# Equivariant graph block: edge attention, then edge convolution, over node tiles

A Trainium2 kernel in raw Bass, and a series of changes to it. Each change is traced through the code, then its result is given.

The kernel walks 416 visits, each pairing one of 392 edge chunks with one of 25 node tiles, twice: a first loop for attention with a running maximum and a second loop for a convolution. Sync loads each visit's data into one of four slots, Pool gathers source rows and builds one-hot matrices, PE multiplies, ACT evaluates functions and copies, and DVE forms products and adds each visit's sum into its node tile. Before, between and after the loops, node phases pass each of the 25 tiles through `row_n`, `TR`, `tr_n` and `DM`. Counting semaphores order the engines: one set per loop (`LA`, `LB`), one set per node phase (`nd`), a chain on `s_dve` for steps inside DVE, and single ones for the setup and the hand-overs between phases.

## The inputs

The reference program's inputs, by name, type and shape:

~~~text
x: float32 [3125, 160]
src: int32 [100000]
dst: int32 [100000]
edge_attr_16: float32 [100000, 16]
edge_attr_4: float32 [100000, 4]
edge_attr_64: float32 [100000, 64]
node_vec1: float32 [3125, 1]
L0_gnn_gamma_s: float32 [64]
L0_gnn_beta_s: float32 [64]
L0_gnn_gamma_v: float32 [32]
L0_gnn_Ws_src: float32 [64, 64]
L0_gnn_Wv_src: float32 [32, 32]
L0_gnn_Ws_dst: float32 [64, 64]
L0_gnn_Wv_dst: float32 [32, 32]
L0_gnn_W_rbf: float32 [16, 224]
L0_gnn_W_alpha: float32 [96, 64]
L0_gnn_alpha_dot: float32 [1, 4, 16]
L0_gnn_Ws_val: float32 [96, 64]
L0_gnn_Wv_val: float32 [128, 32]
L0_gnn_Wg: float32 [64, 32]
L0_gnn_w2_ss: float32 [64]
L0_gnn_w2_sv: float32 [64]
L0_gnn_w2_vs: float32 [32]
L0_gnn_w2_vv0: float32 [32]
L0_gnn_w2_vv1: float32 [32]
L0_gnn_Ws_vlin: float32 [96, 64]
L0_gnn_Wv_vlin: float32 [128, 32]
L0_gnn_Wps: float32 [64, 64]
L0_gnn_Wpv: float32 [32, 32]
L1_gnn_lin1_ws: float32 [64, 64]
L1_gnn_lin1_wv: float32 [32, 32]
L1_gnn_fc_w1: float32 [64, 64]
L1_gnn_fc_w2: float32 [64, 224]
L1_gnn_sc_ws: float32 [64, 96]
L1_gnn_sc_wv: float32 [32, 32]
L1_gnn_lin2_ws: float32 [96, 96]
L1_gnn_lin2_wv: float32 [128, 32]
~~~

## The kernel

This version passes the check below. Parts that the changes do not touch are left out, as marked.

~~~python
from contextlib import ExitStack
import numpy as np
import concourse.bass as bass
from concourse import mybir
F32 = mybir.dt.float32
I32 = mybir.dt.int32
ALU = mybir.AluOpType
ACT = mybir.ActivationFunctionType
AX = mybir.AxisListType
P = 128
N = 3125
NT = -(-N // P)
NP = NT * P
E = 100000
G = 2
CH = G * P
U = 4
NCH = 392
EP = NCH * CH
VS = NCH + NT - 1
S = 64
C = 32
D = S + 3 * C
H = 4
HW = D // H + 1
MW = 96 + 3 * 128
EPS = 1e-5
NEG = -1e30
R2, R3 = 2.0 ** -0.5, 3.0 ** -0.5
assert VS % U == 0 and NCH * CH >= E
def ax(ap, *dims):
    return bass.AP(ap.tensor, ap.offset, [list(ap.ap[0])] + [list(d) for d in dims])
class Chain:
    def __init__(self, eng, sem):
        self.eng, self.sem, self.n = eng, sem, 0
    def add(self, ins):
        self.n += 1
        return ins.then_inc(self.sem, 1)
    def wait(self):
        self.eng.wait_ge(self.sem, self.n)
    def step(self, ins):
        self.add(ins)
        self.wait()
    def restart(self):
        self.wait()
        self.eng.sem_clear(self.sem)
        self.n = 0
class Visit:
    def __init__(self, first, base=None):
        self.first, self.base = first, base
        self.slot = first % U
        self.par = first % 2
    def __add__(self, d):
        return Visit(self.first + d, self.base)
    @property
    def num(self):
        return self.first if self.base is None else self.base + self.first
    def round(self, per):
        if self.base is None:
            return per * (self.first // U + 1)
        return self.base * (per // U) + per * (self.first // U + 1)
    def reused(self):
        return self.base is not None or self.first >= U
def program(nc, a, out):
    ctx = ExitStack()
    with ctx:
        def sb(name, shape, dt=F32):
            return ctx.enter_context(nc.sbuf_tensor(name, shape, dt))
        def ps(name, shape):
            return ctx.enter_context(nc.psum_tensor(name, shape, F32))
        def sem(name):
            return ctx.enter_context(nc.semaphore(name))
        src_tab = nc.dram_tensor("src_tab", [NP, D], F32)
        hid_tab = nc.dram_tensor("hid_tab", [NP, D], F32)
        vis_tab = nc.dram_tensor("vis_tab", [2, U * P], I32)
# ... lines 76 to 105 left out
        X = sb("X", [P, NT, D])
        HN = sb("HN", [P, NT, D])
        TAB = sb("TAB", [P, NT, D])
        SC = sb("SC", [P, NT, 192])
        XN = SC[:, :, :].rearrange("p j f -> p (j f)")[:, 0:NT * D].rearrange("p (j f) -> p j f", j=NT)
        ACC = sb("ACC", [P, NT, MW])
# ... lines 112 to 114 left out
        DT = ACC[:, :, :].rearrange("p j f -> p (j f)")[:, NT * H * HW:NT * (H * HW + D)]\
# ... lines 116 to 137 left out
        SV = sb("SV", [P, G, D + 64])
        M = sb("M", [P, 2, G, MW])
# ... lines 140 to 144 left out
        MT = sb("MT", [P, 4, G, P])
# ... lines 146 to 160 left out
        HX = sb("HX", [P, G, H, HW])
# ... lines 162 to 164 left out
        W = ps("W", [P, G, 512])
        TR = ps("TR", [P, 8, P])
        DM = ps("DM", [P, 512])
        E1 = ps("E1", [P, G, 256])
        HP = ps("HP", [P, 512])
        AG = ps("AG", [P, 512])
        W_1 = TR[:, :, :].rearrange("p a b -> p (a b)").rearrange("p (g f) -> p g f", g=G)
        Wr = [W, W_1]
        s_const = sem("s_const")
        s_zero = sem("s_zero")
        s_w = sem("s_w")
        s_prep = sem("s_prep")
# ... lines 177 to 179 left out
        s_vst = sem("s_vst")
        s_vis = sem("s_vis")
        s_passed = sem("s_passed")
        s_dve = sem("s_dve")
        s_pool = sem("s_pool")
        s_act = sem("s_act")
        s_nrm = [sem(f"s_nrm{i}") for i in range(5)]
        s_sq = sem("s_sq")
        s_tab0 = sem("s_tab0")
        s_tab0d = sem("s_tab0d")
        s_tab1 = sem("s_tab1")
        s_tab1d = sem("s_tab1d")
        s_out = sem("s_out")
        s_outd = sem("s_outd")
        nd = {ph: {k: sem(f"{ph}_{k}") for k in ("row", "tr", "cp", "mm", "ev")} for ph in ("n0", "e0", "n1", "fi")}
        def node_tiles(eng, body):
            body(0, True)
            with eng.Fori(1, NT) as j:
                body(j, False)
        def node_pe(pe, ph, feats, mats):
            s = nd[ph]
            def body(j, first):
                if not first:
                    pe.wait_ge(s["cp"], j)
                pe.wait_ge(s["row"], j + 1)
                for b, (lo, w) in enumerate(feats):
                    ins = nc.tensor.transpose(TR[0:w, b, :], row_n[:, lo:lo + w], ident[:, :])
                ins.then_inc(s["tr"], 1)
                pe.wait_ge(s["cp"], j + 1)
                if not first:
                    pe.wait_ge(s["ev"], j)
                for o, lhs, rhs in mats:
                    ins = nc.tensor.matmul(o, lhs, rhs, start=True, stop=True)
                ins.then_inc(s["mm"], 1)
            node_tiles(pe, body)
        def node_act(act, ph, rows, width):
            def body(j, first):
                if not first:
                    act.wait_ge(nd[ph]["tr"], j)
                nc.scalar.activation(row_n[:, 0:width], rows[:, bass.ds(j, 1), :].rearrange("p a f -> p (a f)"),
                                     ACT.Copy).then_inc(nd[ph]["row"], 1)
            node_tiles(act, body)
        def loop_visits(eng, total, lead, tail, stage):
            for t in range(-lead, U):
                stage(Visit(t), total)
            with eng.Fori(U, total - U, U) as base:
                for u in range(U):
                    stage(Visit(u, base), None)
            for t in range(total - U, total + tail):
                stage(Visit(t), total)
        def inside(v, total):
            return total is None or 0 <= v.first < total
        LA = dict(ld=[sem(f"a_ld{u}") for u in range(U)], ga=[sem(f"a_ga{u}") for u in range(U)],
                  **{k: sem(f"a_{k}") for k in ("cvt", "z", "oh", "oht", "pre", "msg", "dup", "m", "t1", "c1", "e1", "th", "a4", "ab",
                                     "sv2", "dup2", "m2", "mx", "t2", "c2", "h", "d", "ex", "hx", "exs", "sc", "acc")})
        LB = dict(ld=[sem(f"b_ld{u}") for u in range(U)], ga=[sem(f"b_ga{u}") for u in range(U)],
                  **{k: sem(f"b_{k}") for k in ("cvt", "oh", "fc", "hid", "hy", "w", "dup", "m", "sc", "acc")})
        def products(dve, ch, SVt, w_s0, w_sv, w_vs, w_dot, w_cr, Mt, dup_wait):
            nc.vector.tensor_tensor(Mt[:, :, 0:S], SVt[:, :, 0:S], w_s0, ALU.mult)
# ... lines 239 to 255 left out
            return nc.vector.tensor_tensor(Mt[:, :, S:96], tD[:, :, :], tA[:, :, 2], ALU.add)
        def norm(dve, ch, xin, lo, w, groups, mean_over, var_over, centre, s_centred, s_squared, dst, relu):
            cols = slice(lo, lo + w)
            if centre:
# ... lines 260 to 281 left out
        def _(sp):
            n = 0
            def load(dst, src):
                nonlocal n
                sp.dma_start(dst, src).then_inc(s_const, 16)
                n += 1
            def rows(v):
                return v.rearrange("(f a) -> f a", a=1)
# ... lines 290 to 306 left out
            load(w2v[96:128, :], rows(a["w2_vv1"]))
            load(ws_val_t[:, :], a["Ws_val_T"])
            load(wg[:, :], a["Wg"])
            load(adot[:, :], a["adot_rep"])
            load(gam_s[:, :], rows(a["gamma_s"]))
            load(bet_s[:, :], rows(a["beta_s"]))
            load(n0s[:, 0:S], a["Ws_src"])
            load(n0s[:, S:2 * S], a["Ws_dst"])
            load(e0s[:, :], a["Wps"])
            load(n1s[:, 0:96], a["sc_ws"])
            load(n1s[:, 96:160], a["lin1_ws"])
            load(fc1[:, 0:64], a["fc_w1"])
            load(fc1[:, 64:128], a["fc_w1"])
            load(l2s[:, :], a["lin2_ws"])
            load(l2v[:, :], a["lin2_wv"])
            sp.wait_ge(s_zero, 6)
            load(w_edge1[0:64, 0:64], a["fc_w2"][:, 0:64])
            load(w_edge1[0:64, 64:96], a["fc_w2"][:, 128:160])
            for k in range(3):
                rs, b = slice(64 * ((k + 1) % 2), 64 * ((k + 1) % 2) + 64), 96 + P * k
                load(w_edge1[rs, b:b + 64], a["fc_w2"][:, 64:128])
                load(w_edge1[rs, b + 64:b + 128], a["fc_w2"][:, 160:224])
            for k in range(3):
                r, c = slice(C * k, C * k + C), C * k
                load(gam_v[r, :], rows(a["gamma_v"]))
                load(n0v[r, c:c + C], a["Wv_src"])
                load(n0v[r, 96 + c:96 + c + C], a["Wv_dst"])
                load(e0v[r, c:c + C], a["Wpv"])
                load(n1v[r, c:c + C], a["sc_wv"])
                load(n1v[r, 96 + c:96 + c + C], a["lin1_wv"])
                rr, b = slice(16 * (k + 1), 16 * (k + 2)), 96 + P * k
                load(w_edge0[rr, b:b + 64], a["W_rbf"][:, 64:128])
                load(w_edge0[rr, b + 64:b + 128], a["W_rbf"][:, 160:224])
            load(w_edge0[0:16, 0:64], a["W_rbf"][:, 0:64])
            load(w_edge0[0:16, 64:96], a["W_rbf"][:, 128:160])
            n_const[0] = n
            sp.wait_ge(s_tcol, 1)
            with nc.allow_non_contiguous_dma(reason="512 words once"):
                for r in range(2):
                    sp.dma_start(vis_tab.ap()[r, :].rearrange("(c p) -> p c", p=P), tcoli[:, r, :]).then_inc(s_vst, 16)
            sp.wait_ge(s_vst, 32)
            sp.dma_start(vis[:, :, :].rearrange("a r v -> a (r v)"),
                         vis_tab.ap().rearrange("(a r) v -> a (r v)", a=1)).then_inc(s_vis, 16)
            sp.wait_ge(s_vis, 16)
            sp.wait_ge(s_tab0, 1)
            sp.dma_start(src_tab.ap().rearrange("(j p) f -> p j f", p=P), TAB[:, :, :]).then_inc(s_tab0d, 16)
            def visit_loads(v, total, L, free, extra):
                if not inside(v, total):
                    return
                T = sp.value_load(vis[0:1, 0, bass.ds(v.num, 1)], min_val=0, max_val=NCH - 1)
                if v.reused():
                    sp.wait_ge(L[free], v.num - (U - 1))
                s = v.slot
                sp.dma_start(sd[:, s, :], a["sd"][bass.ds(T, 1)].rearrange("t p c -> (t p) c")).then_inc(L["ld"][s], 16)
                sp.dma_start(yed[:, s, :], a["yed"][bass.ds(T, 1)].rearrange("t p c -> (t p) c")).then_inc(L["ld"][s], 16)
                extra(T, s)
            def extra0(T, s):
                row = a["drow"][bass.ds(T, 1), :]
                sp.dma_start(drow[:, s, :], row.to_broadcast([P, CH])).then_inc(LA["ld"][s], 16)
                for k in range(4):
                    yr = a["yT"][k:k + 1, bass.ds(T, 1), :].rearrange("a t e -> a (t e)")
                    sp.dma_start(yrep[16 * k:16 * k + 16, s, 0, :], yr.to_broadcast([16, CH])).then_inc(LA["ld"][s], 16)
                rb = a["rbfT"][:, bass.ds(T, 1), :].rearrange("r t e -> r (t e)")
                for k in range(4):
                    sp.dma_start(rrep[16 * k:16 * k + 16, s, :], rb).then_inc(LA["ld"][s], 16)
            def extra1(T, s):
                for k in range(4):
                    yr = a["yT"][k:k + 1, bass.ds(T, 1), :].rearrange("a t e -> a (t e)")
                    sp.dma_start(yrep[64 * (k % 2):64 * (k % 2) + 64, s, k // 2, :],
                                 yr.to_broadcast([64, CH])).then_inc(LB["ld"][s], 16)
                sp.dma_start(rrep[:, s, :], a["e64T"][:, bass.ds(T, 1), :].rearrange("r t e -> r (t e)"))\
                    .then_inc(LB["ld"][s], 16)
            loop_visits(sp, VS, 0, 0, lambda v, total: visit_loads(v, total, LA, "m2", extra0))
            sp.wait_ge(s_tab1, 1)
            sp.dma_start(hid_tab.ap().rearrange("(j p) f -> p j f", p=P), TAB[:, :, :]).then_inc(s_tab1d, 16)
            loop_visits(sp, VS, 0, 0, lambda v, total: visit_loads(v, total, LB, "sc", extra1))
            sp.wait_ge(s_out, 1)
            sp.dma_start(out.rearrange("(j p) f -> p j f", p=P), X[:, :, :]).then_inc(s_outd, 16)
            sp.wait_ge(s_outd, 16)
            sp.wait_ge(s_tab0d, 16)
            sp.wait_ge(s_tab1d, 16)
        n_loads = n_const[0]
        @block.gpsimd
        def _(pool):
            ch = Chain(pool, s_pool)
            nc.gpsimd.memset(ones[:, :], 1.0)
            for t in (gam_v, n0v, e0v, n1v, w_edge0, w_edge1):
                nc.gpsimd.memset(t[:, :], 0.0).then_inc(s_zero, 1)
            nc.gpsimd.memset(m_run[:, :, :], NEG)
            nc.gpsimd.memset(ACC[:, :, :], 0.0).then_inc(s_prep, 1)
            pool.wait_ge(s_vis, 16)
            pool.wait_ge(s_tab0d, 16)
            def wait(sem, count):
                pool.wait_ge(sem, count)
                pool.sem_inc(s_passed, 1)
            def gathers(v, L, tab, nld):
                s = v.slot
                wait(L["ld"][s], v.round(16 * nld))
                for g in range(G):
                    pool.indirect_dma_start(gat[:, s, g * D:(g + 1) * D], None, tab.ap(),
                                            bass.IndirectOffsetOnAxis(ap=sd[:, s, g:g + 1], axis=0))\
                        .then_inc(L["ga"][s], 16)
            def columns(v, L):
                s = v.slot
                J = pool.value_load(vis[0:1, 1, bass.ds(v.num, 1)], min_val=0, max_val=NT - 1)
                nc.gpsimd.tensor_copy(ncol[:, s, :], nodecon[:, bass.ds(J, 1), :].rearrange("p a f -> p (a f)"))
                nc.gpsimd.tensor_copy(sdf[:, s, :], sd[:, s, G:2 * G]).then_inc(L["cvt"], 1)
                wait(L["cvt"], v.num + 1)
            def one_hot_edges(v):
                s = v.slot
                for g in range(G):
                    ins = nc.gpsimd.tensor_scalar(ohE[:, s, g, :], iota[:, :], sdf[:, s, g:g + 1],
                                                  ncol[:, s, 1:2], ALU.subtract, ALU.is_equal)
                return ins
            def stage0(v, total):
                if not inside(v, total):
                    return
                s = v.slot
                gathers(v, LA, src_tab, 11)
                nc.gpsimd.tensor_tensor(zt[:, s, :], rrep[:, s, :], yrep[0:64, s, 0, :], ALU.mult).then_inc(LA["z"], 1)
                if v.reused():
                    wait(LA["sc"], v.num - (U - 1))
                columns(v, LA)
                nc.gpsimd.tensor_scalar(ohT[:, s, :], drow[:, s, :], ncol[:, s, 0:1], None, ALU.is_equal)\
                    .then_inc(LA["oht"], 1)
                wait(LA["oht"], v.num + 1)
                nc.gpsimd.tensor_scalar(mneg[:, s, :], ohT[:, s, :], 1.0, -NEG, ALU.subtract, ALU.mult)
                one_hot_edges(v).then_inc(LA["oh"], 1)
            loop_visits(pool, VS, 0, 0, stage0)
            pool.wait_ge(s_nrm[0], 1)
            nc.gpsimd.memset(ACC[:, :, :], 0.0).then_inc(s_prep, 1)
            pool.wait_ge(s_tab1d, 16)
            def stage1(v, total):
                if not inside(v, total):
                    return
                gathers(v, LB, hid_tab, 7)
                if v.reused():
                    wait(LB["sc"], v.num - (U - 1))
                columns(v, LB)
                one_hot_edges(v).then_inc(LB["oh"], 1)
            loop_visits(pool, VS, 0, 0, stage1)
        @block.tensor
        def _(pe):
            pe.wait_ge(s_const, 16 * n_loads)
            nc.tensor.matmul(DM[0:96, 0:C], ws_val_t[:, :], wg[:, :], start=True, stop=True).then_inc(s_wsg, 1)
            pe.wait_ge(s_bnd, 1)
            pe.wait_ge(s_prep, 1)
            nc.tensor.matmul(E1[:, :, :].rearrange("p g f -> p (g f)")[:, 0:NCH], ones[:, :], lastf[:, :],
                             start=True, stop=True).then_inc(s_wsg, 1)
            pe.wait_ge(s_nrm[1], 1)
            node_pe(pe, "n0", [(S, 96), (0, S)], [
                (ax(DM[:, 0:1], (D, 2), (1, S)), tr_n[0:S, 1, :], n0s[:, :].rearrange("p (a f) -> p a f", a=2)),
                (ax(DM[:, S:S + 1], (D, 2), (1, 96)), tr_n[0:96, 0, :], n0v[:, :].rearrange("p (a f) -> p a f", a=2))])
            def pre0(v, total):
# ... lines 461 to 463 left out
                J = pe.value_load(vis[0:1, 1, bass.ds(v.num, 1)], min_val=0, max_val=NT - 1)
# ... lines 465 to 475 left out
            def turn(Mt, sem_done):
                for b, (lo, w) in enumerate([(0, 96)] + [(96 + P * k, P) for k in range(3)]):
                    for g in range(G):
                        ins = nc.tensor.transpose(TR[0:w, b * G + g, :], Mt[:, g, lo:lo + w], ident[:, :])
                ins.then_inc(sem_done, 1)
# ... lines 481 to 497 left out
            def ab(v, total):
                if not inside(v, total):
                    return
                pe.wait_ge(LA["a4"], v.num + 1)
                if total is None or v.first + 1 < total:
                    pe.wait_ge(LA["c1"], v.num + 2)
                for h in range(H):
                    for g in range(G):
                        ins = nc.tensor.transpose(TR[:, h * G + g, :], ax(a4[:, v.slot, g, h:h + 1], (0, P)), ident[:, :])
                ins.then_inc(LA["ab"], 1)
# ... lines 508 to 526 left out
            def sc0(v, total):
                if not inside(v, total):
                    return
                pe.wait_ge(LA["hx"], v.num + 1)
                pe.wait_ge(LA["exs"], v.num + 1)
                if v.base is not None or v.first >= 1:
                    pe.wait_ge(LA["acc"], v.num)
                for g in range(G):
                    ins = nc.tensor.matmul(AG[:, 0:H * HW], ohE[:, v.slot, g, :],
                                           HX[:, g].rearrange("p h f -> p (h f)"), start=(g == 0), stop=(g == G - 1))
                ins.then_inc(LA["sc"], 1)
            def stage0(t, total):
                t2(t + -2, total)
                f2(t, total)
                sc0(t + -2, total)
                pre0(t + 1, total)
                ab(t + -1, total)
            pe.wait_ge(s_prep, 3)
            pe.wait_ge(s_tab0, 1)
            pe.wait_ge(s_vis, 16)
            loop_visits(pe, VS, 1, 2, stage0)
            pe.wait_ge(s_nrm[0], 1)
            node_pe(pe, "e0", [(S, 96), (0, S)], [
                (DM[:, 0:S], tr_n[0:S, 1, :], e0s[:, :]), (DM[:, S:D], tr_n[0:96, 0, :], e0v[:, :])])
            pe.wait_ge(s_nrm[2], 1)
            node_pe(pe, "n1", [(S, 96), (0, S)], [
                (DM[:, 0:160], tr_n[0:S, 1, :], n1s[:, :]), (DM[:, 160:352], tr_n[0:96, 0, :], n1v[:, :])])
            def fc(v, total):
                if not inside(v, total):
                    return
                pe.wait_ge(LB["ld"][v.slot], v.round(16 * 7))
                if v.base is not None or v.first >= 1:
                    pe.wait_ge(LB["hid"], v.num)
                nc.tensor.matmul(DM[:, 0:CH], fc1[:, :], rrep[:, v.slot, :], start=True, stop=True).then_inc(LB["fc"], 1)
            def w1(v, total):
                if not inside(v, total):
                    return
                pe.wait_ge(LB["hy"], v.num + 1)
                if v.base is not None or v.first >= 2:
                    pe.wait_ge(LB["m"], v.num - 1)
                for g in range(G):
                    for kk, (lo, w) in enumerate(((0, 96 + P), (96 + P, 2 * P))):
                        ins = nc.tensor.matmul(Wr[v.par][:, g, lo:lo + w], hidy[:, v.par, kk, g * P:(g + 1) * P],
                                               w_edge1[:, lo:lo + w], start=True, stop=True)
                ins.then_inc(LB["w"], 1)
            def sc1(v, total):
                if not inside(v, total):
                    return
                pe.wait_ge(LB["oh"], v.num + 1)
                pe.wait_ge(LB["m"], v.num + 1)
                if v.base is not None or v.first >= 1:
                    pe.wait_ge(LB["acc"], v.num)
                for g in range(G):
                    ins = nc.tensor.matmul(AG[:, 0:MW], ohE[:, v.slot, g, :], M[:, v.par, g, :],
                                           start=(g == 0), stop=(g == G - 1))
                ins.then_inc(LB["sc"], 1)
            def stage1(t, total):
                w1(t + 1, total)
                fc(t + 3, total)
                sc1(t, total)
            pe.wait_ge(s_tab1, 1)
            loop_visits(pe, VS, 3, 0, stage1)
            pe.wait_ge(s_nrm[3], 1)
            node_pe(pe, "fi", [(0, 96)] + [(96 + P * k, P) for k in range(3)], [
                (DM[:, 0:96], tr_n[0:96, 0, :], l2s[:, :])] + [
                (DM[:, 96 + C * k:96 + C * (k + 1)], tr_n[:, 1 + k, :], l2v[:, :]) for k in range(3)])
        @block.scalar
        def _(act):
            def root(i):
                act.wait_ge(s_nc[i], 1)
                nc.scalar.activation(st[:, 0, :], st[:, 4, :], ACT.Sqrt).then_inc(s_ns[i], 1)
            for i in range(3):
                root(i)
            act.wait_ge(s_nrm[1], 1)
            node_act(act, "n0", XN, D)
            def dup(v, total, L, wait_name, src, sem_done):
                if not inside(v, total):
                    return
                act.wait_ge(L[wait_name], v.num + 1)
                nc.scalar.activation(src[:, :, D:D + 64], src[:, :, S:S + 64], ACT.Copy).then_inc(L[sem_done], 1)
            def copies(v, total, turned, dst, sem_done, freed):
                if not inside(v, total):
                    return
                act.wait_ge(LA[turned], v.num + 1)
                if v.base is not None or v.first >= 1:
                    act.wait_ge(LA[freed], v.num)
                nc.scalar.activation(dst[0:96, 0].rearrange("p g e -> p (g e)"),
                                     TR[0:96, 0:G, :].rearrange("p g e -> p (g e)"), ACT.Copy)
                nc.scalar.activation(dst[:, 1:4].rearrange("p k g e -> p (k g e)"),
                                     TR[:, G:4 * G, :].rearrange("p a e -> p (a e)"), ACT.Copy).then_inc(LA[sem_done], 1)
            def tanh(v, total):
                if not inside(v, total):
                    return
                act.wait_ge(LA["e1"], v.num + 1)
                if v.base is not None or v.first >= 2:
                    act.wait_ge(LA["sv2"], v.num - 1)
                nc.scalar.activation(th[:, v.par], E1[:, :, 64:160], ACT.Tanh, scale=0.5).then_inc(LA["th"], 1)
            def exps(v, total):
                if not inside(v, total):
                    return
                act.wait_ge(LA["d"], v.num + 1)
                if v.base is not None or v.first >= 1:
                    act.wait_ge(LA["hx"], v.num)
                    act.wait_ge(LA["sc"], v.num)
                nc.scalar.activation(cor[:, v.slot, :], mdf[:, v.slot, :], ACT.Exp)
                nc.scalar.activation(ex[:, :], ad[:, :], ACT.Exp).then_inc(LA["ex"], 1)
                act.wait_ge(LA["ex"], v.num + 1)
                nc.scalar.activation(HX[:, :, :, HW - 1].rearrange("p g h -> p (g h)") if False else
                                     ax(HX[:, 0, 0, HW - 1:HW], (HW, G * H)), ex[:, :], ACT.Copy)\
                    .then_inc(LA["exs"], 1)
            def stage0(t, total):
                dup(t, total, LA, "msg", SV, "dup")
                copies(t + -2, total, "t2", MT2, "c2", "h")
                exps(t + -2, total)
                copies(t, total, "t1", MT, "c1", "e1")
                tanh(t, total)
                dup(t + -1, total, LA, "sv2", SV2, "dup2")
            loop_visits(act, VS, 0, 2, stage0)
            act.wait_ge(s_nrm[0], 1)
            node_act(act, "e0", XN, D)
            root(3)
            act.wait_ge(s_nrm[2], 1)
            node_act(act, "n1", HN, D)
            def stage1(t, total):
                v = t + 3
                if inside(v, total):
                    act.wait_ge(LB["fc"], v.num + 1)
                    if v.base is not None or v.first >= 2:
                        act.wait_ge(LB["hy"], v.num - 1)
                    nc.scalar.activation(hid[:, v.par, :], DM[:, 0:CH], ACT.Silu, scale=0.125).then_inc(LB["hid"], 1)
                v = t
                if inside(v, total):
                    act.wait_ge(LB["ga"][v.slot], v.round(16 * G))
                    if v.base is not None or v.first >= 1:
                        act.wait_ge(LB["m"], v.num)
                    gv = gat[:, v.slot, :].rearrange("p (g f) -> p g f", g=G)
                    nc.scalar.activation(SV[:, :, 0:D], gv, ACT.Copy)
                    nc.scalar.activation(SV[:, :, D:D + 64], gv[:, :, S:S + 64], ACT.Copy).then_inc(LB["dup"], 1)
            loop_visits(act, VS, 3, 0, stage1)
            act.wait_ge(s_nrm[3], 1)
            node_act(act, "fi", ACC, MW)
            act.wait_ge(s_nrm[4], 1)
            nc.scalar.activation(TAB[:, :, 0:64], SC[:, :, 0:64], ACT.Silu)
            nc.scalar.activation(TAB[:, :, 64:96], SC[:, :, 64:96], ACT.Sigmoid).then_inc(s_sq, 1)
        @block.vector
        def _(dve):
            ch = Chain(dve, s_dve)
            TT, TS = nc.vector.tensor_tensor, nc.vector.tensor_scalar
# ... lines 675 to 678 left out
            ws = 1.0 / (8.0 * 4.0)
            for lo, dims, f in ((0, [(1, 96)], ws), (96, [(P, 3), (1, 64)], ws), (160, [(P, 3), (1, C)], ws * R3),
                                (192, [(P, 3), (1, C)], ws * R2)):
                v = ax(w_edge1[:, lo:lo + 1], *dims)
                TS(v, v, f, None, ALU.mult)
            TS(w2s[64:96, :], w2s[64:96, :], R3, None, ALU.mult)
# ... lines 685 to 690 left out
            ch.step(nc.vector.tensor_copy(lastf[:, :], last[:, :]))
            TT(lastf[:, :], lastf[:, :], tplus[:, :], ALU.add).then_inc(s_bnd, 1)
            dve.wait_ge(s_wsg, 2)
            ch.step(nc.vector.tensor_copy(bound[:, :], E1[:, :, :].rearrange("p g f -> p (g f)")[:, 0:NCH]))
            for c in range(U):
                ch.step(TS(cmpv[:, :], bound[:, :], vcol[:, c:c + 1], None, ALU.is_le))
                ch.step(nc.vector.tensor_reduce(tcol[:, 0, c:c + 1], cmpv[:, :], AX.X, ALU.add))
            ch.step(TT(tcol[:, 1, :], vcol[:, :], tcol[:, 0, :], ALU.subtract))
            nc.vector.tensor_copy(tcoli[:, :, :], tcol[:, :, :]).then_inc(s_tcol, 1)
            norm(dve, ch, X, 0, D, 1, D, D, True, s_nc[0], s_ns[0], HN, True)
            norm(dve, ch, HN, 0, S, 1, S, S, True, s_nc[1], s_ns[1], XN, False)
            norm(dve, ch, HN, S, 96, 1, C, C, False, s_nc[2], s_ns[2], XN, False)
            dve.sem_inc(s_nrm[1], 1)
            def node_dve(ph, evac, out_done, copy_out):
                s = nd[ph]
                def body(j, first):
                    dve.wait_ge(s["tr"], j + 1)
                    copy_out().then_inc(s["cp"], 1)
                    dve.wait_ge(s["mm"], j + 1)
                    evac(j).then_inc(s["ev"], 1)
                node_tiles(dve, body)
            def scaled_copy():
                TS(tr_n[0:S, 1, :], TR[0:S, 1, :], gam_s[:, 0:1], bet_s[:, 0:1], ALU.mult, ALU.add)
                return TS(tr_n[0:96, 0, :], TR[0:96, 0, :], gam_v[:, 0:1], None, ALU.mult)
            def plain_copy():
                nc.vector.tensor_copy(tr_n[0:S, 1, :], TR[0:S, 1, :])
                return nc.vector.tensor_copy(tr_n[0:96, 0, :], TR[0:96, 0, :])
            def tile_of(t, j):
                return t[:, bass.ds(j, 1)].rearrange("p a f -> p (a f)")
            def evac_n0(j):
                nc.vector.tensor_copy(tile_of(TAB, j), DM[:, 0:D])
                return nc.vector.tensor_copy(tile_of(DT, j), DM[:, D:2 * D])
            dve.wait_ge(s_prep, 1)
            node_dve("n0", evac_n0, None, scaled_copy)
            dve.wait_ge(nd["n0"]["ev"], NT)
            dve.sem_inc(s_tab0, 1)
            dve.sem_inc(s_prep, 2)
            ch.wait()
            dve.wait_ge(s_vis, 16)
            def a_part(v, total):
# ... lines 731 to 741 left out
                products(dve, ch, SV, W[:, :, 0:S],
# ... lines 743 to 745 left out
                         lambda g: ax(W[:, g, 192:193], (P, 3), (1, C)),
                         M[:, 0], lambda: dve.wait_ge(LA["dup"], v.num + 1)).then_inc(LA["m"], 1)
            def hx_part(v, total):
                if not inside(v, total):
                    return
                s = v.slot
                dve.wait_ge(LA["h"], v.num + 1)
                ch.step(TT(ad[:, :], a4[:, s].rearrange("p g h -> p (g h)"), HP[:, G * D:G * D + G * H], ALU.subtract))
                TS(ad[:, :], ad[:, :], 0.0, None, ALU.min).then_inc(LA["d"], 1)
                dve.wait_ge(LA["ex"], v.num + 1)
                if v.base is not None or v.first >= 1:
                    dve.wait_ge(LA["sc"], v.num)
                TT(ax(HX[:, 0, 0, 0:1], (HW, G * H), (1, D // H)), ax(HP[:, 0:1], (D // H, G * H), (1, D // H)),
                   ax(ex[:, 0:1], (1, G * H), (0, D // H)), ALU.mult).then_inc(LA["hx"], 1)
# ... lines 760 to 776 left out
            def acc_part(v, total):
                if not inside(v, total):
                    return
                J = dve.value_load(vis[0:1, 1, bass.ds(v.num, 1)], min_val=0, max_val=NT - 1)
                tj = accA[:, bass.ds(J, 1), :].rearrange("p a f -> p (a f)")
                if v.base is not None or v.first >= 1:
                    dve.wait_ge(LA["acc"], v.num)
                ch.step(TT(atmp[:, :, :], tj.rearrange("p (h f) -> p h f", h=H),
                           ax(cor[:, v.slot, 0:1], (1, H), (0, HW)), ALU.mult))
                dve.wait_ge(LA["sc"], v.num + 1)
                TT(tj, atmp[:, :, :].rearrange("p h f -> p (h f)"), AG[:, 0:H * HW], ALU.add).then_inc(LA["acc"], 1)
            def m2_part(v, total):
# ... lines 789 to 794 left out
                products(dve, ch, SV2, ax(y[:, 0, 0:1], (4, G), (0, S)),
# ... lines 796 to 798 left out
                         lambda g: ax(y[:, g, 1:2], (1, 3), (0, C)),
                         M2, lambda: dve.wait_ge(LA["dup2"], v.num + 1)).then_inc(LA["m2"], 1)
            def mx_part(v, total):
                if not inside(v, total):
                    return
                s = v.slot
                J = dve.value_load(vis[0:1, 1, bass.ds(v.num, 1)], min_val=0, max_val=NT - 1)
# ... lines 806 to 814 left out
            def stage0(t, total):
                ch.restart()
                a_part(t, total)
                hx_part(t + -2, total)
                b1_part(t + -1, total)
                acc_part(t + -2, total)
                m2_part(t + -1, total)
                mx_part(t + -1, total)
            loop_visits(dve, VS, 0, 2, stage0)
            ch.restart()
            dve.wait_ge(LA["acc"], VS)
            aj = accA.rearrange("p j (h f) -> p j h f", h=H)
            den = XN[:, :, 0:H]
# ... lines 828 to 841 left out
            def evac_e0(j):
                return TT(tile_of(X, j), tile_of(X, j), DM[:, 0:D], ALU.add)
            node_dve("e0", evac_e0, None, plain_copy)
            dve.wait_ge(nd["e0"]["ev"], NT)
            norm(dve, ch, X, 0, D, 1, D, D, True, s_nc[3], s_ns[3], HN, True)
            dve.sem_inc(s_nrm[2], 1)
            def evac_n1(j):
                nc.vector.tensor_copy(tile_of(SC, j)[:, 0:96], DM[:, 0:96])
                nc.vector.tensor_copy(tile_of(SC, j)[:, 96:192], DM[:, 160:256])
                nc.vector.tensor_copy(tile_of(TAB, j)[:, 0:S], DM[:, 96:160])
                return nc.vector.tensor_copy(tile_of(TAB, j)[:, S:D], DM[:, 256:352])
            node_dve("n1", evac_n1, None, plain_copy)
            dve.wait_ge(nd["n1"]["ev"], NT)
            cs, cv = S ** -0.5, C ** -0.5
            ch.step(TT(TAB[:, :, :], TAB[:, :, :], ax(attr[:, 0:1], (1, NT), (0, D)), ALU.mult))
# ... lines 857 to 860 left out
            def hy(v, total):
                if not inside(v, total):
                    return
                dve.wait_ge(LB["hid"], v.num + 1)
                if v.base is not None or v.first >= 2:
                    dve.wait_ge(LB["w"], v.num - 1)
                for kk in range(2):
                    ins = TT(hidy[:, v.par, kk, :], hid[:, v.par, :], yrep[:, v.slot, kk, :], ALU.mult)
                ins.then_inc(LB["hy"], 1)
            def m_part(v, total):
# ... lines 871 to 874 left out
                if v.base is not None or v.first >= 2:
                    dve.wait_ge(LB["sc"], v.num - 1)
                w = Wr[v.par]
                products(dve, ch, SV, w[:, :, 0:S],
# ... lines 879 to 881 left out
                         lambda g: ax(w[:, g, 192:193], (P, 3), (1, C)),
                         M[:, v.par], lambda: None).then_inc(LB["m"], 1)
            def acc1(v, total):
                if not inside(v, total):
                    return
                J = dve.value_load(vis[0:1, 1, bass.ds(v.num, 1)], min_val=0, max_val=NT - 1)
                dve.wait_ge(LB["sc"], v.num + 1)
                if v.base is not None or v.first >= 1:
                    dve.wait_ge(LB["acc"], v.num)
                TT(tile_of(ACC, J), tile_of(ACC, J), AG[:, 0:MW], ALU.add).then_inc(LB["acc"], 1)
            def stage1(t, total):
                ch.restart()
                m_part(t, total)
                hy(t + 2, total)
                acc1(t + -1, total)
            loop_visits(dve, VS, 2, 1, stage1)
            ch.restart()
            dve.wait_ge(LB["acc"], VS)
            TS(SC[:, :, 0:96], SC[:, :, 0:96], cs, None, ALU.mult)
            ch.step(TS(SC[:, :, 96:192], SC[:, :, 96:192], cv, None, ALU.mult))
            dve.sem_inc(s_nrm[3], 1)
            def four_copies():
                nc.vector.tensor_copy(tr_n[0:96, 0, :], TR[0:96, 0, :])
                return nc.vector.tensor_copy(tr_n[:, 1:4, :], TR[:, 1:4, :])
            def evac_fi(j):
                TS(o_n[:, 0:96], DM[:, 0:96], 96.0 ** -0.5, None, ALU.mult)
                ch.add(TS(o_n[:, 96:192], DM[:, 96:192], 128.0 ** -0.5, None, ALU.mult))
                ch.wait()
                ins = TT(tile_of(SC, j), tile_of(SC, j), o_n[:, :], ALU.add)
                return ins
            s = nd["fi"]
            def body(j, first):
                ch.restart()
                dve.wait_ge(s["tr"], j + 1)
                four_copies().then_inc(s["cp"], 1)
                dve.wait_ge(s["mm"], j + 1)
                if not first:
                    dve.wait_ge(s["ev"], j)
                evac_fi(j).then_inc(s["ev"], 1)
            node_tiles(dve, body)
            dve.wait_ge(s["ev"], NT)
            ch.restart()
            ch.step(TT(SC[:, :, :], SC[:, :, :], ax(attr[:, 0:1], (1, NT), (0, 192)), ALU.mult))
            dve.wait_ge(s_tab1d, 16)
            dve.sem_inc(s_nrm[4], 1)
            dve.wait_ge(s_sq, 1)
            for k in range(3):
                ins = TT(SC[:, :, 96 + C * k:96 + C * (k + 1)], SC[:, :, 96 + C * k:96 + C * (k + 1)],
                         TAB[:, :, 64:96], ALU.mult)
            ch.step(ins)
            TT(X[:, :, 0:S], X[:, :, 0:S], TAB[:, :, 0:S], ALU.add)
            ch.step(TT(X[:, :, S:D], X[:, :, S:D], SC[:, :, 96:192], ALU.add))
            dve.sem_inc(s_out, 1)
def _columns():
    return np.concatenate([np.arange(S)] + [S + 3 * np.arange(C) + k for k in range(3)])
def kernel(**inputs):
    import concourse.bacc as bacc
    from concourse.bass_utils import run_bass_kernel_spmd
    g = {k: np.ascontiguousarray(v) for k, v in inputs.items()}
    perm = _columns()
    def chunks(v, pad):
        full = np.full((EP,) + v.shape[1:], pad, v.dtype)
        full[:E] = v
        return full
# ... lines 946 to 975 left out
    aps = {k: nc.dram_tensor("in_" + k, v.shape, mybir.dt.from_np(v.dtype), kind="ExternalInput").ap()
           for k, v in arr.items()}
    out = nc.dram_tensor("out_x", (NP, D), F32, kind="ExternalOutput").ap()
# ... lines 979 to 985 left out
~~~

## The check

Each version is built for the chip and then run in the instruction-level simulator with its race detector on. The run must end, and the outputs must be finite and agree with the reference within bounds. A version can fail by a data race (a PSUM bank conflict among them), a semaphore race, a deadlock, NaN or inf, wrong values, a read of memory that it has not written, or a refusal by the build. The simulator fills memory that was never written with NaN and refuses most reads of bytes that still belong to an earlier tile.

## Change 1, to the kernel above

~~~diff
--- before.py
+++ after.py
@@ -192,33 +192,26 @@
         s_out = sem("s_out")
         s_outd = sem("s_outd")
         nd = {ph: {k: sem(f"{ph}_{k}") for k in ("row", "tr", "cp", "mm", "ev")} for ph in ("n0", "e0", "n1", "fi")}
-        def node_tiles(eng, body):
-            body(0, True)
-            with eng.Fori(1, NT) as j:
-                body(j, False)
         def node_pe(pe, ph, feats, mats):
             s = nd[ph]
-            def body(j, first):
-                if not first:
-                    pe.wait_ge(s["cp"], j)
+            def body(j):
+                pe.wait_ge(s["cp"], j)
                 pe.wait_ge(s["row"], j + 1)
                 for b, (lo, w) in enumerate(feats):
                     ins = nc.tensor.transpose(TR[0:w, b, :], row_n[:, lo:lo + w], ident[:, :])
                 ins.then_inc(s["tr"], 1)
                 pe.wait_ge(s["cp"], j + 1)
-                if not first:
-                    pe.wait_ge(s["ev"], j)
+                pe.wait_ge(s["ev"], j)
                 for o, lhs, rhs in mats:
                     ins = nc.tensor.matmul(o, lhs, rhs, start=True, stop=True)
                 ins.then_inc(s["mm"], 1)
-            node_tiles(pe, body)
+            with pe.Fori(0, NT) as j:
+                body(j)
         def node_act(act, ph, rows, width):
-            def body(j, first):
-                if not first:
-                    act.wait_ge(nd[ph]["tr"], j)
+            with act.Fori(0, NT) as j:
+                act.wait_ge(nd[ph]["tr"], j)
                 nc.scalar.activation(row_n[:, 0:width], rows[:, bass.ds(j, 1), :].rearrange("p a f -> p (a f)"),
                                      ACT.Copy).then_inc(nd[ph]["row"], 1)
-            node_tiles(act, body)
         def loop_visits(eng, total, lead, tail, stage):
             for t in range(-lead, U):
                 stage(Visit(t), total)
@@ -703,12 +696,11 @@
             dve.sem_inc(s_nrm[1], 1)
             def node_dve(ph, evac, out_done, copy_out):
                 s = nd[ph]
-                def body(j, first):
+                with dve.Fori(0, NT) as j:
                     dve.wait_ge(s["tr"], j + 1)
                     copy_out().then_inc(s["cp"], 1)
                     dve.wait_ge(s["mm"], j + 1)
                     evac(j).then_inc(s["ev"], 1)
-                node_tiles(dve, body)
             def scaled_copy():
                 TS(tr_n[0:S, 1, :], TR[0:S, 1, :], gam_s[:, 0:1], bet_s[:, 0:1], ALU.mult, ALU.add)
                 return TS(tr_n[0:96, 0, :], TR[0:96, 0, :], gam_v[:, 0:1], None, ALU.mult)
@@ -910,15 +902,14 @@
                 ins = TT(tile_of(SC, j), tile_of(SC, j), o_n[:, :], ALU.add)
                 return ins
             s = nd["fi"]
-            def body(j, first):
+            with dve.Fori(0, NT) as j:
                 ch.restart()
                 dve.wait_ge(s["tr"], j + 1)
                 four_copies().then_inc(s["cp"], 1)
                 dve.wait_ge(s["mm"], j + 1)
-                if not first:
+                if True:
                     dve.wait_ge(s["ev"], j)
                 evac_fi(j).then_inc(s["ev"], 1)
-            node_tiles(dve, body)
             dve.wait_ge(s["ev"], NT)
             ch.restart()
             ch.step(TT(SC[:, :, :], SC[:, :, :], ax(attr[:, 0:1], (1, NT), (0, 192)), ALU.mult))
~~~

The change replaces the peeled first tile and `Fori(1, NT)` with one `Fori(0, NT)` in every node phase, so waits that tile 0 skipped now run with `j` equal to zero. Two things are to be checked: whether each wait on `cp`, `ev` and `tr` is already satisfied at tile 0, and whether the count that `ch.restart()` fixes inside the `fi` loop matches `s_dve` on every iteration.

Each phase owns its `row`, `tr`, `cp`, `mm` and `ev`, which start at 0. At tile 0 ACT's wait on `tr`, PE's waits on `cp` and `ev` and, in `fi`, DVE's wait on `ev` ask for 0 and pass. Then ACT posts `row` 1, PE's transposes `tr` 1, DVE's copies `cp` 1, PE's matmuls `mm` 1 and `evac` posts `ev` 1. At tile `j` the same waits ask for all `j` earlier tiles, so `row_n`, `TR` and `DM` are free before they are refilled. The 25 trips equal the former 1 + 24, so `dve.wait_ge(nd["n0"]["ev"], NT)` gets its count.

The `fi` body is traced once, so `ch.restart()` fixes the `n` it finds. Before the loop a restart sets 0 and `ch.step(TS(SC[:, :, 96:192], SC[:, :, 96:192], cv, None, ALU.mult))` leaves `n` and `s_dve` at 1. In the body the restart waits for 1 and clears, and the one `ch.add` in `evac_fi` makes 1 again. Trip 0 enters with 1, every later trip enters with 1, and the restart after the loop also asks for 1.

Verdict: it passes the check.

Result: the version passed the check.

## Change 2, on top of change 1

~~~diff
--- before.py
+++ after.py
@@ -312,13 +312,15 @@
             load(fc1[:, 64:128], a["fc_w1"])
             load(l2s[:, :], a["lin2_ws"])
             load(l2v[:, :], a["lin2_wv"])
-            sp.wait_ge(s_zero, 6)
-            load(w_edge1[0:64, 0:64], a["fc_w2"][:, 0:64])
-            load(w_edge1[0:64, 64:96], a["fc_w2"][:, 128:160])
-            for k in range(3):
-                rs, b = slice(64 * ((k + 1) % 2), 64 * ((k + 1) % 2) + 64), 96 + P * k
-                load(w_edge1[rs, b:b + 64], a["fc_w2"][:, 64:128])
-                load(w_edge1[rs, b + 64:b + 128], a["fc_w2"][:, 160:224])
+            for half in range(2):
+                rs = slice(64 * half, 64 * half + 64)
+                load(w_edge1[rs, 0:64], a["fc_w2"][:, 0:64])
+                load(w_edge1[rs, 64:96], a["fc_w2"][:, 128:160])
+                for k in range(3):
+                    b = 96 + P * k
+                    load(w_edge1[rs, b:b + 64], a["fc_w2"][:, 64:128])
+                    load(w_edge1[rs, b + 64:b + 128], a["fc_w2"][:, 160:224])
+            sp.wait_ge(s_zero, 5)
             for k in range(3):
                 r, c = slice(C * k, C * k + C), C * k
                 load(gam_v[r, :], rows(a["gamma_v"]))
@@ -372,7 +374,7 @@
             loop_visits(sp, VS, 0, 0, lambda v, total: visit_loads(v, total, LA, "m2", extra0))
             sp.wait_ge(s_tab1, 1)
             sp.dma_start(hid_tab.ap().rearrange("(j p) f -> p j f", p=P), TAB[:, :, :]).then_inc(s_tab1d, 16)
-            loop_visits(sp, VS, 0, 0, lambda v, total: visit_loads(v, total, LB, "sc", extra1))
+            loop_visits(sp, VS, 0, 0, lambda v, total: visit_loads(v, total, LB, "m", extra1))
             sp.wait_ge(s_out, 1)
             sp.dma_start(out.rearrange("(j p) f -> p j f", p=P), X[:, :, :]).then_inc(s_outd, 16)
             sp.wait_ge(s_outd, 16)
@@ -383,7 +385,7 @@
         def _(pool):
             ch = Chain(pool, s_pool)
             nc.gpsimd.memset(ones[:, :], 1.0)
-            for t in (gam_v, n0v, e0v, n1v, w_edge0, w_edge1):
+            for t in (gam_v, n0v, e0v, n1v, w_edge0):
                 nc.gpsimd.memset(t[:, :], 0.0).then_inc(s_zero, 1)
             nc.gpsimd.memset(m_run[:, :, :], NEG)
             nc.gpsimd.memset(ACC[:, :, :], 0.0).then_inc(s_prep, 1)
@@ -558,9 +560,11 @@
                 if v.base is not None or v.first >= 2:
                     pe.wait_ge(LB["m"], v.num - 1)
                 for g in range(G):
-                    for kk, (lo, w) in enumerate(((0, 96 + P), (96 + P, 2 * P))):
-                        ins = nc.tensor.matmul(Wr[v.par][:, g, lo:lo + w], hidy[:, v.par, kk, g * P:(g + 1) * P],
-                                               w_edge1[:, lo:lo + w], start=True, stop=True)
+                    for k in range(4):
+                        r = slice(64 * (k % 2), 64 * (k % 2) + 64)
+                        lo, w = (0, 96) if k == 0 else (96 + P * (k - 1), P)
+                        ins = nc.tensor.matmul(Wr[v.par][:, g, lo:lo + w], hidy[r, v.par, k // 2, g * P:(g + 1) * P],
+                                               w_edge1[r, lo:lo + w], start=True, stop=True)
                 ins.then_inc(LB["w"], 1)
             def sc1(v, total):
                 if not inside(v, total):
~~~

The change fills both halves of `w_edge1` with weights, drops its memset, splits the matmuls in `w1` into 64-row pieces, and gates second-loop loads on `m`. Two things are to be checked: whether each piece pairs the right rows of `hidy` and `w_edge1` and covers `Wr`, and whether `LB["m"]` implies that every reader of a slot, `columns` on `sd` included, has finished.

`yrep` holds component `k` in rows `64 * (k % 2)` at index `k // 2`, and `hy` carries that layout into `hidy`. The pieces use the same rows and index, with columns 0:96, 96:224, 224:352 and 352:480, so pairing and cover are right: 480 is `MW`. The start rows are another matter. For one `g`, piece 0 starts at partition 0 and piece 1 at partition 64, two row tiles, and both write all 128 partitions of `Wr[v.par][:, g, ...]`. One `g` is 512 fp32, exactly one bank.

The Trainium skill's TensorE page says matmuls in distinct row groups run concurrently, and its PSUM page says different row tiles may not access one bank at the same time and that software must order them. Between the two pieces stands no wait, so visit 0 already collides in `W`.

`LB["m"]` is a second fault: `columns` reads `sd` and feeds `sc1`, not `m`. The first refill needs `m` at 1, which is posted from the `w` that these matmuls fill, so the collision is met first.

Verdict: it fails with a data race.

Result: the version failed with a data race.

~~~text
PsumBankConflict: PSUM bank conflict (core 0): PE WRITE(W) and the earlier PE WRITE(W) both use PSUM bank 0, partitions 0-31, and nothing orders them: the earlier instruction is PE instruction #20273 and engine PE is only synchronized with PE instructions through #20271. PSUM collision: two Tensor Engine matmuls from different row tiles (stationary operands at SBUF partitions 0 and 64, tiling mode 64x128) write the same PSUM bank quadrant (partitions 0-127 and 0-127) without ordering. The PE array runs different row tiles of one tiling mode concurrently; on trn2 this is NRT error 1004 (PSUM_COLLISION) at 4 or more fp32 columns per matmul and silently wrong sums at 1-2 columns. Order the two with a semaphore wait, or put them on different banks. (neuron-cc's scheduler fences such pairs, in a pass concourse does not run; Tile serializes the accesses to each PSUM bank.)
[cut]
~~~

## Change 3, on top of change 1

~~~diff
--- before.py
+++ after.py
@@ -312,13 +312,15 @@
             load(fc1[:, 64:128], a["fc_w1"])
             load(l2s[:, :], a["lin2_ws"])
             load(l2v[:, :], a["lin2_wv"])
-            sp.wait_ge(s_zero, 6)
-            load(w_edge1[0:64, 0:64], a["fc_w2"][:, 0:64])
-            load(w_edge1[0:64, 64:96], a["fc_w2"][:, 128:160])
-            for k in range(3):
-                rs, b = slice(64 * ((k + 1) % 2), 64 * ((k + 1) % 2) + 64), 96 + P * k
-                load(w_edge1[rs, b:b + 64], a["fc_w2"][:, 64:128])
-                load(w_edge1[rs, b + 64:b + 128], a["fc_w2"][:, 160:224])
+            for half in range(2):
+                rs = slice(64 * half, 64 * half + 64)
+                load(w_edge1[rs, 0:64], a["fc_w2"][:, 0:64])
+                load(w_edge1[rs, 64:96], a["fc_w2"][:, 128:160])
+                for k in range(3):
+                    b = 96 + P * k
+                    load(w_edge1[rs, b:b + 64], a["fc_w2"][:, 64:128])
+                    load(w_edge1[rs, b + 64:b + 128], a["fc_w2"][:, 160:224])
+            sp.wait_ge(s_zero, 5)
             for k in range(3):
                 r, c = slice(C * k, C * k + C), C * k
                 load(gam_v[r, :], rows(a["gamma_v"]))
@@ -372,7 +374,7 @@
             loop_visits(sp, VS, 0, 0, lambda v, total: visit_loads(v, total, LA, "m2", extra0))
             sp.wait_ge(s_tab1, 1)
             sp.dma_start(hid_tab.ap().rearrange("(j p) f -> p j f", p=P), TAB[:, :, :]).then_inc(s_tab1d, 16)
-            loop_visits(sp, VS, 0, 0, lambda v, total: visit_loads(v, total, LB, "sc", extra1))
+            loop_visits(sp, VS, 0, 0, lambda v, total: visit_loads(v, total, LB, "m", extra1))
             sp.wait_ge(s_out, 1)
             sp.dma_start(out.rearrange("(j p) f -> p j f", p=P), X[:, :, :]).then_inc(s_outd, 16)
             sp.wait_ge(s_outd, 16)
@@ -558,9 +560,11 @@
                 if v.base is not None or v.first >= 2:
                     pe.wait_ge(LB["m"], v.num - 1)
                 for g in range(G):
-                    for kk, (lo, w) in enumerate(((0, 96 + P), (96 + P, 2 * P))):
-                        ins = nc.tensor.matmul(Wr[v.par][:, g, lo:lo + w], hidy[:, v.par, kk, g * P:(g + 1) * P],
-                                               w_edge1[:, lo:lo + w], start=True, stop=True)
+                    for k in range(4):
+                        r = slice(64 * (k % 2), 64 * (k % 2) + 64)
+                        lo, w = (0, 96) if k == 0 else (96 + P * (k - 1), P)
+                        ins = nc.tensor.matmul(Wr[v.par][:, g, lo:lo + w], hidy[r, v.par, k // 2, g * P:(g + 1) * P],
+                                               w_edge1[r, lo:lo + w], start=True, stop=True)
                 ins.then_inc(LB["w"], 1)
             def sc1(v, total):
                 if not inside(v, total):
~~~

The change loads weights into both halves of `w_edge1` ahead of a wait on `s_zero` lowered to 5, splits the matmuls in `w1` into 64-row pieces, and gates second-loop loads on `m`. Two things are to be checked: whether `LB["m"]` implies that every reader of a slot has finished, and whether the loads into `w_edge1` are ordered against every other write to it, Pool's memsets included.

`columns` on Pool reads `sd[:, s, G:2 * G]`, and its result reaches `sc1` through `LB["oh"]`, beside `m`. The products that post `m` take `SV` and `w`, so `m` at 1 lets visit 4 refill slot 0 without covering visit 0's `columns`. That is a fault, but one of the second loop.

Pool's memsets run over `(gam_v, n0v, e0v, n1v, w_edge0, w_edge1)`, each adding 1 to `s_zero`; `w_edge1` is the sixth and writes zeros to all 128 rows. SP now issues 2 × 8 = 16 loads into both halves of `w_edge1` ahead of `sp.wait_ge(s_zero, 5)`, so that wait orders none of them. Its count of 5 is also complete with `w_edge0`. Loads and memset write the same bytes unordered, and a memset landing last leaves zeros for weights.

A third fault is in `w1`, where pieces at rows 0 and 64 write one bank unordered. PE starts only after `pe.wait_ge(s_const, 16 * n_loads)`, and SP refills later still, so the constant loads race first.

Verdict: it fails with a data race.

Result: the version failed with a data race.

~~~text
RaceCondition: Single-core race (core 0)
WRITE(w_edge1) without proper synchronization with prior op WRITE(w_edge1) which is Pool instruction #11, but this WRITE is only synchronized with Pool instructions through #4. The current op is SDMA packets on HWDGE queue of SP (qSPDynamicHW) engines 0,1,2,3,4,5,6,7,8,9,10,11,12,13,14,15 (#32 on engine 0).
Prior Instruction I-1244 :  PL Memset out=[dt.float32@w_edge1_set:[[480, 128], [1, 480]]] mode=Const constant=0  update:S[s_zero]++1
Current Instruction I-84 :  SP DMACopy out=[dt.float32@w_edge1_set:[[480, 64], [1, 64]]] in=[dt.float32@in_fc_w2_set:[[224, 64], [1, 64]]] queue=qSPDynamicHW mode=Copy oob_is_err=True cce_op=AluOpType.bypass single_packet=False ant_dge_precooked=False  update:S[s_const]+=16
~~~
